# A change to a kernel

A Trainium2 kernel in raw Bass for eight cores. Each change is traced through the code before it is run; then its result is given, and at the end why.

## The inputs

From the reference program:

~~~python
kernel_name = 'mk_seq_postln_d1_jaxref_1024_6555d8'
def setup_inputs(seed: int = 0):
    np.random.seed(seed)
    _w = jnp.asarray
    def _L0_attn_setup():
        import jax, jax.numpy as jnp
        import numpy as np
        B, S, D, H = (2, 2048, 1024, 16)
        HD = D // H
        key = jax.random.key(seed)
        k1, k2, k3 = jax.random.split(key, 3)
        x = jax.random.normal(k1, (B, S, D), dtype=jnp.float32)
        c_attn_kernel = 0.02 * jax.random.normal(k2, (3 * D, D), dtype=jnp.float32)
        c_attn_bias = jnp.zeros((3 * D,), dtype=jnp.float32)
        c_proj_kernel = 0.02 * jax.random.normal(k3, (D, D), dtype=jnp.float32)
        c_proj_bias = jnp.zeros((D,), dtype=jnp.float32)
        return {'hidden_states': x, 'c_attn_kernel': c_attn_kernel, 'c_attn_bias': c_attn_bias, 'c_proj_kernel': c_proj_kernel, 'c_proj_bias': c_proj_bias}
    _L0_attn_in = _L0_attn_setup()
    def _L0_ffn_setup():
        import jax, jax.numpy as jnp
        import numpy as np
        N_EMBD = 1024
        N_STATE = 4096
        key = jax.random.key(seed)
        k_x, k_w1, k_b1, k_w2, k_b2 = jax.random.split(key, 5)
        x = jax.random.normal(k_x, (4, 2048, N_EMBD), dtype=jnp.float32)
        w1 = jax.random.normal(k_w1, (N_EMBD, N_STATE), dtype=jnp.float32) * (1.0 / np.sqrt(N_EMBD))
        b1 = jax.random.normal(k_b1, (N_STATE,), dtype=jnp.float32) * 0.02
        w2 = jax.random.normal(k_w2, (N_STATE, N_EMBD), dtype=jnp.float32) * (1.0 / np.sqrt(N_STATE))
        b2 = jax.random.normal(k_b2, (N_EMBD,), dtype=jnp.float32) * 0.02
        return {'x': x, 'w1': w1, 'b1': b1, 'w2': w2, 'b2': b2}
    _L0_ffn_in = _L0_ffn_setup()
    _d = {
        "L0_attn_hidden_states": _L0_attn_in["hidden_states"],
        "L0_attn_c_attn_kernel": _L0_attn_in["c_attn_kernel"],
        "L0_attn_c_attn_bias": _L0_attn_in["c_attn_bias"],
        "L0_attn_c_proj_kernel": _L0_attn_in["c_proj_kernel"],
        "L0_attn_c_proj_bias": _L0_attn_in["c_proj_bias"],
        "L0_ffn_w1": _L0_ffn_in["w1"],
        "L0_ffn_b1": _L0_ffn_in["b1"],
        "L0_ffn_w2": _L0_ffn_in["w2"],
        "L0_ffn_b2": _L0_ffn_in["b2"],
    }
    _x0 = _d["L0_attn_hidden_states"]
    _d["L0_attn_hidden_states"] = jax.random.normal(jax.random.fold_in(jax.random.key(seed), 1), (8, 4096, 1024), dtype=_x0.dtype)
    del _x0
    return _d
~~~

## The kernel

This version passes the check below. Parts that the changes do not touch are left out, as marked.

~~~python
import numpy as np
import ml_dtypes
from collections import deque
import concourse.bass as bass
import concourse.mybir as mybir
from concourse.bass_utils import run_bass_kernel_spmd
F32 = mybir.dt.float32
BF16 = mybir.dt.bfloat16
AF = mybir.ActivationFunctionType
ALU = mybir.AluOpType
AX = mybir.AxisListType
S = 4096
D = 1024
FF = 4096
NPAIR = 8
NG = 8
QB = 512
NKT = 32
TB = 256
NP = 7
NB = S // TB
EPS = 1e-5
HB = 2 * S + 32 * 260
HALF = 12
REST = 20
HA = 128 * HALF
LATE = 5
# ... lines 28 to 34 left out
UNITS = [(p, g, j) for p, g in BLOCKS for j in range(4 * g + 3)]
NU = len(UNITS)
ROUNDS = 2 * NB
XR = 5
# ... lines 39 to 44 left out
class Plan:
    def __init__(self):
        self.steps = []
        self.count = {}
        self.at = {}
        self.start_of = {}
        self.end_of = {}
        for i, (p, g, j) in enumerate(UNITS):
            if j == 0:
                self.start_of[p, g] = i
            self.end_of[p] = i
        self.late = self.start_of[LATE, 0]
        self.wa_next = 0
# ... lines 58 to 63 stand in the diff
        self.bank_free = [None, None]
        self.bank_next = 0
        self.bank_open = [False, False]
        self.sq_next = 0
# ... lines 68 to 70 left out
        self.wqk_done = {}
        self.wv_done = {}
# ... lines 73 to 84 left out
        self.loaded_at = {}
# ... lines 86 to 89 left out
        self.x2b_free = [None, None]
# ... lines 91 to 95 left out
    def tick(self, sem, *event, by=1):
        self.count[sem] = self.count.get(sem, 0) + by
        self.at[event] = (sem, self.count[sem])
    def step(self, *what):
        self.steps.append(what)
    def load(self, sem, *event):
        self.tick(sem, *event, by=16)
# ... lines 103 to 117 left out
    def bank(self, opens=False):
        i = self.bank_next
        if self.bank_open[i]:
            i = 1 - i
        self.bank_next = 1 - i
        self.bank_open[i] = opens
        return i
# ... lines 125 to 216 left out
    def qk_pairs(self, p, g):
        def part(n):
            def go():
                if n == 0:
                    self.bank_open[0] = self.bank_open[1] = True
                self.step("qkp", p, g, n, tuple(self.bank_free))
                if n == 7:
                    self.tick("bank_full", "qkh", p, g)
                if n == 15:
                    self.tick("bank_full", "qkf", p, g)
                    for qi in range(2):
                        self.tick("bank_out", "qk", p, qi, g)
                        self.bank_free[qi] = ("qk", p, qi, g)
                    for qi in range(2):
                        self.tick("squared", "sq", p, qi, g)
                    self.step("qkp_out", p, g, tuple(self.sq_free))
                    self.wqk_done[p] = ("qkf", p, g)
                    self.bank_open[0] = self.bank_open[1] = False
                    if g == NG - 1 and p + 2 < NPAIR:
                        self.load(f"wqk{p % 2}", "wqk", p + 2)
                        self.step("load_wqk", p + 2)
                    self.ready = self.now + 2
                return n == 7
            return go
        return self.paired(1.0, part)
    def norm_pair(self, p, g):
        def go():
            for qi in range(2):
                self.tick("bank_full", "sum", p, qi, g)
                self.step("sum", p, qi, g, qi, qi, self.bank_free[qi])
                self.sq_free[qi] = ("sum", p, qi, g)
                self.tick("bank_out", "max", p, qi, g)
                self.bank_free[qi] = ("max", p, qi, g)
            self.bound(p, g)
            self.ready = self.now + 2
        self.heads.add(go)
        return [(3.0, go)]
    def v_pairs(self, vp, a):
        def part(n):
            def go():
                if n == 0:
                    self.bank_open[0] = self.bank_open[1] = True
                self.step("vpp", vp, a, n, tuple(self.bank_free))
                if n == 7:
                    self.tick("bank_full", "vh", vp, a)
                if n == 15:
                    self.tick("bank_full", "vf", vp, a)
                    for b in range(2):
                        self.tick("bank_out", "v", vp, a + b)
                        self.bank_free[b] = ("v", vp, a + b)
                    self.wv_done[vp] = ("vf", vp, a)
                    self.bank_open[0] = self.bank_open[1] = False
                    if a == NKT - 2 and vp < 2:
                        self.load(f"wv{vp % 2}", "wv", vp + 2)
                        self.step("load_wv", vp + 2)
                    self.ready = self.now + 1
                return n == 7
            return go
        return self.paired(0.5, part)
    def add(self, steps, need, free):
        self.fill.extend((c, go, need, free) for c, go in steps)
    def defer(self, units, do):
        self.later.append((self.now + units, do))
# ... lines 280 to 283 left out
    def run_fill(self, i, upto=None):
# ... lines 285 to 296 left out
        while self.fill:
            c, go, need, free = self.fill[0]
# ... lines 299 to 333 left out
    def turn(self, k):
# ... lines 335 to 340 left out
        def stored():
            self.load(f"at{k % 4}", "attn", k)
            self.step("store_at", k)
        def there():
            self.turned_g = g
            self.next_at()
# ... lines 347 to 355 stand in the diff
        self.tick("scores", "scores", i)
        self.alternate[1] = True
    def exp(self, i):
# ... lines 359 to 365 left out
    def attention(self):
# ... lines 367 to 373 left out
        self.add(work, start_of[1, 0], 0)
        self.add(tail, start_of[1, 0], 2)
        tail, last_need, free = [], 0, start_of[1, 0]
        for need, (work, nxt) in early:
            if tail:
                self.add(work[:4] + tail, last_need, free)
                self.add(work[4:], need, free)
            else:
                self.add(work, need, free)
# ... lines 383 to 403 stand in the diff
            self.unit_starts(i)
            self.run_halves()
            if i + 1 < NU:
# ... lines 407 to 417 left out
            waiting.append(i)
            hold = 3 if UNITS[waiting[0]][2] == 0 and i + 1 < NU else 2
# ... lines 420 to 438 left out
        while self.turns:
            self.turn(self.turns.popleft()[1])
        self.run_later()
# ... lines 442 to 464 stand in the diff
        after.update({self.end_of[6] + 2 + 9 * c: 6 + c for c in range(3)})
        if i in after:
            self.load_wb(i)
    def load_wa(self, i, gap):
        c = self.wa_next
        if c in (0, 8) or i >= self.wa_at[c - 1] + gap:
            self.wa_next = c + 1
            self.wa_at[c] = i
            self.load(f"wa_{c}", "wa", c)
# ... lines 474 to 479 left out
    def load_x(self, m):
        n, c = divmod(m, 2)
        self.load(f"xr{m % XR}", "xr", n, c)
        self.step("load_x", n, c)
# ... lines 484 to 486 left out
        self.loaded_at[n] = self.now
# ... lines 488 to 493 left out
    def bias(self, n, c):
        self.tick("pooled", "bias", n, c)
        self.step("bias", n, c)
    def norm(self, n, c):
        for what in ("stats", "stats", "mean", "var"):
            self.tick("normed", what, n, c)
        self.tick("pooled", "rstd", n, c)
        self.tick("normed", "shift", n, c)
# ... lines 502 to 518 stand in the diff
        self.step("store", n, c)
        if m + XR < 2 * ROUNDS:
            if self.inside_attention:
                self.defer(5, lambda: self.load_x(m + XR))
            else:
                self.load_x(m + XR)
    def store_x2T(self, n):
        self.load(f"sx{at_place(n)}", "sx", n)
        self.step("store_x2T", n)
    def inside(self):
# ... lines 529 to 543 stand in the diff
        def part(k):
            def go():
                if k == 0:
                    self.bank_open[0] = self.bank_open[1] = True
                self.step("in_proj", n, c, k, tuple(self.bank_free))
                if k == 7:
                    self.tick("bank_full", "projh", n, c)
                if k == 15:
                    self.tick("bank_full", "projf", n, c)
                    for oh in range(2):
                        self.tick("bank_out", "y", n, c, oh)
                        self.bank_free[oh] = ("y", n, c, oh)
                    self.step("in_proj_out", n, c)
                    self.norm1(n, c)
                    self.bank_open[0] = self.bank_open[1] = False
                    self.ready = self.now + 2
                    if c == 1:
                        self.done_at["proj", n] = self.now
                        self.at_free[n] = ("projf", n, 1)
                        self.next_at()
                return k == 7
            return go
        return self.paired(1.0, part)
    def in_turn(self, n):
        out = []
        for c in range(2):
            def go(c=c):
                u = self.bank()
                self.tick("bank_full", "xturned", n, c)
                self.step("xturn", n, c, 4 + u, self.bank_free[u], self.x2t_free.get(n - 1), n - 1)
                self.x2b_free[c] = ("xturned", n, c)
                self.tick("bank_out", "x2T", n, c)
                self.bank_free[u] = ("x2T", n, c)
                if c == 1:
                    self.store_x2T(n)
                self.ready = self.now + 1
            self.heads.add(go)
            out.append((2.0, go))
        return out
    def in_f1(self, n):
        def go():
            for hc in range(HALF):
                self.step("in_f1", n, hc, self.bank_free[hc % 2])
                self.tick("f1_full", "f1", n, hc)
                self.tick("gelu", "gelu", n, hc)
                self.bank_free[hc % 2] = ("gelu", n, hc)
            self.x2t_free[n] = ("f1", n, HALF - 1)
            self.burst = 2
            return True
        self.heads.add(go)
        return [(0.0, go)]
    def in_f2(self, n, c):
        def part(k):
            def go():
                if k == 0:
                    self.bank_open[0] = self.bank_open[1] = True
                self.step("in_f2", n, c, k, tuple(self.bank_free))
                if k == HALF - 1:
                    self.tick("bank_full", "f2h", n, c)
                if k == 2 * HALF - 1:
                    self.tick("bank_full", "f2f", n, c)
                    for oh in range(2):
                        self.tick("bank_out", "acc", n, c, oh)
                        self.bank_free[oh] = ("acc", n, c, oh)
                    self.step("in_f2_out", n, c)
                    self.bank_open[0] = self.bank_open[1] = False
                    self.ready = self.now + 2
                    self.store(n, c)
                    if c == 1:
                        self.bias(n + 2, 0)
                        self.bias(n + 2, 1)
                return k == HALF - 1
            return go
        out = [(1.0, part(k)) for k in range(2 * HALF)]
        self.heads.add(out[0][1])
        return out
# ... lines 620 to 659 left out
        n, hc = BEHIND[ui]
# ... lines 661 to 672 left out
    def finish(self, n):
# ... lines 674 to 682 left out
    def ffn(self):
# ... lines 684 to 690 left out
        for ui, (n, hc) in enumerate(BEHIND):
            last = hidden(n) - 1
# ... lines 693 to 714 left out
            if hc == last:
                steps = self.proj_steps(n + 2) if n + 2 < NB else []
# ... lines 717 to 739 left out
class Queue:
# ... lines 741 to 745 left out
    def wait_ge(self, sem, value):
        if self.passed.get(sem, 0) >= value:
            return
        self.passed[sem] = value
        if not self.on_instruction:
            self.eng.wait_ge(sem, value)
            return
        if self.next and self.next[0] is not sem:
            self.eng.wait_ge(*self.next)
        self.next = (sem, value)
# ... lines 756 to 760 left out
def build_nc():
    nc = bass.Bass("TRN2", target_bir_lowering=False)
    def din(name, shape):
        return nc.dram_tensor(name, shape, F32, kind="ExternalInput").ap()
# ... lines 765 to 768 left out
    wp_d = din("wp", [D, D])
    w1_d = din("w1", [D, FF])
    w2_d = din("w2", [FF, D])
# ... lines 772 to 780 left out
    idb_d = nc.inline_tensor(np.eye(128, dtype=np.float32).astype(ml_dtypes.bfloat16), "idb")
# ... lines 782 to 785 left out
    idb = sb("idb_s", 128, BF16)
# ... lines 787 to 792 left out
    lnst = sb("lnst", 256, F32)
    cexp = sb("cexp", 4, F32)
    rden = sb("rden", 32, F32)
    bvb = sb("bvb", D, F32)
    bigA = sb("xT", 8 * S, BF16)
# ... lines 798 to 800 left out
    bigC = sb("work", 19968, BF16)
# ... lines 802 to 811 left out
    def cut(cols):
        a = bigC[:, c_at[0] : c_at[0] + cols]
# ... lines 814 to 816 left out
    pbuf = [cut(1024) for _ in range(NP)]
    attN = [cut(512) for _ in range(3)]
    attC = [cut(512) for _ in range(4)]
    sq = [cut(512) for _ in range(2)]
    both = c_at[0]
# ... lines 822 to 834 stand in the diff
    w1b += [va[1][:, 2560 * i : 2560 * i + 2560] for i in range(3)]
    w1b += [third[:, 2560 * i : 2560 * i + 2560] for i in range(3)]
    w2b = [bigB[:, 2048 * i : 2048 * i + 2048] for i in range(4)]
# ... lines 838 to 850 stand in the diff
        return PS[:, 512 * i : 512 * i + 512]
    plan = Plan()
    steps = plan.steps
    sems = {name: nc.alloc_semaphore("s_" + name) for name in plan.count}
    def at(*event):
        name, value = plan.at[event]
        return sems[name], value
    t, v, sc, gp, sy = nc.tensor, nc.vector, nc.scalar, nc.gpsimd, nc.sync
    end_values = ("values", NU - 1)
    def rows(n, c):
        return xbuf[(2 * n + c) % XR]
    def tensor_program():
        pe = Queue(t, True)
        def two_tiles(lhs0, rhs0, out0, lhs1, rhs1, out1, start, stop):
            x = t.matmul(out0, lhs0, rhs0, start=start, stop=stop, skip_group_check=True)
            y = t.matmul(out1, lhs1, rhs1, start=start, stop=stop, skip_group_check=True)
            return x, y
# ... lines 868 to 909 left out
        def half(i, swap, first, acc_free):
# ... lines 911 to 920 left out
            for jt, a0, q0 in tiles(g, j):
                for c in range(q0 // 128, 4):
                    for r in range(2):
                        h = r ^ swap
                        o = 130 * NKT * (p % 2) + 130 * jt + 65 * h
                        rows = slice(64 * r, 64 * r + 64)
# ... lines 927 to 933 left out
        for kind, *a in steps:
# ... lines 935 to 960 left out
            elif kind == "v":
                vp, ta, h, u, free = a
                if h == 0:
                    pe.wait_ge(*at(*free))
                    pe.wait_ge(*at("wv", vp))
# ... lines 966 to 971 left out
            elif kind == "qkp":
                p, g, n, free = a
                turned, fc = divmod(n, 8)
# ... lines 975 to 985 left out
                m, last = two_tiles(w[0:64, o0 : o0 + 128], xT[0:64, xs], bank(4 + qi0),
                                    w[64:128, o1 : o1 + 128], xT[64:128, xs], bank(4 + qi1), n == 0, n == 15)
                pe(m)
                if n in (7, 15):
                    last.then_inc(sems["bank_full"], 1)
            elif kind == "vpp":
                vp, ta, n, free = a
                turned, fc = divmod(n, 8)
                if n == 0:
                    pe.wait_ge(*at(*free[0]))
                    pe.wait_ge(*at(*free[1]))
                    pe.wait_ge(*at("wv", vp))
                    pe.wait_ge(*at("x", ta // 4) if ta > 3 else at("x", 0, 6))
                if n == 8:
                    pe.wait_ge(*at("vh", vp, ta))
                u0, u1 = (1, 0) if turned else (0, 1)
# ... lines 1002 to 1004 left out
                m, last = two_tiles(xT[0:64, c0 : c0 + 128], w[0:64, ws], bank(4 + u0)[:, 0:256],
# ... lines 1006 to 1008 left out
                if n in (7, 15):
                    last.then_inc(sems["bank_full"], 1)
            elif kind == "turn":
                k, u, free = a
                pb = bank(4 + u).bitcast(BF16)
                pe.wait_ge(*at("idb"))
# ... lines 1015 to 1019 left out
            elif kind == "between":
                pe.wait_ge(*at(*a[0]))
                pe(t.matmul(bank(4)[:, 0:128], ones, idb, start=True, stop=True))
            elif kind == "in_proj":
                n, c, k, free = a
                turned, f = divmod(k, 8)
                if k == 0:
                    pe.wait_ge(*at("wp"))
                    pe.wait_ge(*at("ar", n))
                    pe.wait_ge(*at(*free[0]))
                    pe.wait_ge(*at(*free[1]))
                if k == 8:
# ... lines 1032 to 1040 stand in the diff
            elif kind == "in_f1":
                n, hc, free = a
                if n == 0 and hc == 0:
                    for f in range(8):
                        pe.wait_ge(*at("wa", f))
                pe.wait_ge(*at("x2T", n, 1))
                pe.wait_ge(*at(*free))
                for f in range(8):
                    m = pe(t.matmul(bank(4 + hc % 2)[:, 0:TB], w1[0][f][:, 128 * hc : 128 * hc + 128], x2T[0][:, f, :],
                                    start=f == 0, stop=f == 7))
                m.then_inc(sems["f1_full"], 1)
# ... lines 1052 to 1059 stand in the diff
                if not turned and c == 0:
                    pe.wait_ge(*at("gelu", n, hc))
                if k == HALF:
# ... lines 1063 to 1069 stand in the diff
                pe(m)
                if k in (HALF - 1, 2 * HALF - 1):
                    last.then_inc(sems["bank_full"], 1)
            elif kind == "proj":
                n, c, oh, k, u, free = a
                if k == 0:
# ... lines 1076 to 1082 stand in the diff
                n, c, u, free, _, _ = a
                pb = bank(u).bitcast(BF16)
                pe.wait_ge(*at(*free))
# ... lines 1086 to 1092 stand in the diff
                n, hc = BEHIND[ui]
                if n == NB and hc == 0:
                    for f in range(8):
                        pe.wait_ge(*at("wb", wb_of[1, f]))
                pe.wait_ge(*at("x2T", n, 1))
                pe.wait_ge(*at(*free))
                for f in range(8):
                    m = pe(t.matmul(bank(4 + ui % 2)[:, 0:TB], w1[n // NB][f][:, 128 * hc : 128 * hc + 128],
                                    x2T[at_place(n)][:, f, :], start=f == 0, stop=f == 7))
                m.then_inc(sems["f1_full"], 1)
            elif kind == "f2":
                ui, = a
                n, hc = BEHIND[ui]
# ... lines 1106 to 1112 stand in the diff
                        pe.wait_ge(*at("exp", NU - 2 + c))
                    elif hc == 0:
                        pe.wait_ge(*at("acc", n - 1, c, oh))
                    m = pe(t.matmul(bank(k), hbuf[ui % 4][:, 128 * c : 128 * c + 128], w[:, 512 * oh : 512 * oh + 512],
                                    start=hc == 0, stop=hc == hidden(n) - 1))
                m.then_inc(sems["f2_done"], 1)
    def scalar_program():
        act = Queue(sc, True)
        for kind, *a in steps:
            if kind == "exp":
# ... lines 1123 to 1129 left out
                act(sc.activation(pb, ps, AF.Exp, bias=cb[:, 8 * p + g : 8 * p + g + 1], scale=0.125)).then_inc(
# ... lines 1131 to 1137 left out
            elif kind == "in_f1":
                n, hc, _ = a
# ... lines 1140 to 1142 left out
                act(sc.activation(h_in[hc], bank(4 + hc % 2)[:, 0:TB], AF.Gelu, bias=b1[:, hc : hc + 1])).then_inc(sems["gelu"], 1)
            elif kind == "f1":
                ui, _ = a
# ... lines 1146 to 1148 left out
                act(sc.activation(hbuf[ui % 4], bank(4 + ui % 2)[:, 0:TB], AF.Gelu, bias=b1[:, row : row + 1])).then_inc(
                    sems["gelu"], 1)
    def vector_program():
        dve = Queue(v, True)
        def set_up():
# ... lines 1154 to 1156 left out
            v.memset(cexp, -0.5).then_inc(sems["set"], 1)
            v.memset(sq[0], 0.0).then_inc(sems["set"], 1)
        def qk_out(p, qi, g, u):
            if g == 0 and p == 0:
                dve.wait_ge(*at("bqk"))
            if p in QK_FROM:
                dve.wait_ge(*at(*plan.q_done[QK_FROM[p]]))
            dve(v.tensor_scalar(qk[qi][p][:, QB * g : QB * g + QB], bank(4 + u),
                                bqk[:, 8 * qi + p : 8 * qi + p + 1], None, ALU.add)).then_inc(sems["bank_out"], 1)
# ... lines 1166 to 1175 left out
        def bound(p, g):
# ... lines 1177 to 1180 left out
            else:
                dve.wait_ge(*at("kmin", p, g - 1))
                dve(v.scalar_tensor_tensor(stat[:, m : m + 1], stat[:, kc : kc + 1], -0.0625, stat[:, m - 1 : m],
                                           ALU.mult, ALU.min)).then_inc(sems["bounds"], 1)
            dve.wait_ge(*at("max", p, 0, g))
            dve.wait_ge(*at("kmin", p, g))
            dve(v.scalar_tensor_tensor(cb[:, 8 * p + g : 8 * p + g + 1], stat[:, qc : qc + 1], -0.0625,
                                       stat[:, m : m + 1], ALU.mult, ALU.add)).then_inc(sems["bounds"], 1)
        def v_out(vp, a, src):
            if vp >= 2:
                dve.wait_ge(*at(*plan.q_done[2 * vp - 3]))
            dve.wait_ge(*at("bv") if vp else at("bv0"))
            dve(v.tensor_tensor(va5[vp % 2][:, a, :, :, 0:64], src.rearrange("p (q h c) -> p q h c", q=2, h=2),
                                bvb[:, 256 * vp : 256 * vp + 256].rearrange("p (q h c) -> p q h c", q=2, h=2),
                                ALU.add)).then_inc(sems["bank_out"], 1)
        def divide(k, i):
# ... lines 1197 to 1202 left out
            if k >= 3:
                dve.wait_ge(*at("turned", k - 3))
            dve.wait_ge(*at("recip", k))
# ... lines 1206 to 1212 stand in the diff
                dve(v.bn_stats(lnst[:, o + 6 * h : o + 6 * h + 6], y[:, 512 * h : 512 * h + 512])).then_inc(
                    sems["normed"], 1)
            dve.wait_ge(*at("stats", n, c))
            dve(v.bn_aggr(lnst[:, o + 12 : o + 14], lnst[:, o : o + 12])).then_inc(sems["normed"], 1)
            dve.wait_ge(*at("mean", n, c))
# ... lines 1218 to 1224 stand in the diff
            dve.wait_ge(*at("shift", n, c))
            return rows(n, c), lnst[:, o + 16 : o + 17], lnst[:, o + 17 : o + 18]
        def proj_out(n, c, oh, u):
            y = rows(n, c)[:, 512 * oh : 512 * oh + 512]
            dve.wait_ge(*at("bias", n, c))
            dve(v.tensor_tensor(y, bank(u), y, ALU.add)).then_inc(sems["bank_out"], 1)
        set_up()
        for kind, *a in steps:
# ... lines 1233 to 1247 left out
            elif kind == "qk" and a[3] == 7:
                p, qi, g, _, u, _ = a
                dve.wait_ge(*at("qkf", p, qi, g))
# ... lines 1251 to 1253 left out
            elif kind == "sum":
                p, qi, g, _, u, _ = a
                norm_max(p, qi, g, 4 + u)
            elif kind == "v" and a[2] == 3:
                vp, ta, _, u, _ = a
                dve.wait_ge(*at("vf", vp, ta))
                v_out(vp, ta, bank(4 + u)[:, 0:256])
            elif kind == "qkp_out":
                p, g, free = a
                dve.wait_ge(*at("qkf", p, g))
# ... lines 1264 to 1267 left out
            elif kind == "vpp" and a[2] == 15:
                vp, ta, _, _ = a
                dve.wait_ge(*at("vf", vp, ta))
# ... lines 1271 to 1285 left out
            elif kind == "turn":
                k, u, _ = a
                if k >= 4:
                    dve.wait_ge(*at("attn", k - 4))
                dve.wait_ge(*at("turned", k))
                dve(v.tensor_copy(attC[k % 4], bank(4 + u).bitcast(BF16)[:, 0:512])).then_inc(sems["bank_out"], 1)
            elif kind == "proj" and a[3] == 7:
                n, c, oh, _, u, _ = a
                dve.wait_ge(*at("projf", n, c, oh))
                proj_out(n, c, oh, u)
            elif kind == "in_proj_out":
                n, c = a
                dve.wait_ge(*at("projf", n, c))
                for oh in range(2):
                    proj_out(n, c, oh, 4 + oh)
            elif kind == "in_f2_out":
                n, c = a
                dve.wait_ge(*at("aff", n, c))
                dve.wait_ge(*at("f2f", n, c))
                for oh in range(2):
# ... lines 1306 to 1321 stand in the diff
                    dve.wait_ge(*at(*x2t_free))
                    dve.wait_ge(*at("sx", n0))
                dve.wait_ge(*at("xturned", n, c))
                dve(v.tensor_copy(x2T[at_place(n)][:, :, 128 * c : 128 * c + 128],
                                  bank(u).bitcast(BF16).rearrange("p (f c) -> p f c", f=8))).then_inc(
                    sems["bank_out"], 1)
            elif kind == "empty":
                n, = a
                dve.wait_ge(*at("f2", n, hidden(n) - 1))
                for c in range(2):
                    dve.wait_ge(*at("aff", n, c) if n < NB else at("b2", n, c))
                    for oh in range(2):
                        y = rows(n, c)[:, 512 * oh : 512 * oh + 512]
                        dve(v.tensor_tensor(y, bank(2 * c + oh), y, ALU.add)).then_inc(sems["f2_out"], 1)
            elif kind == "finish":
                n, = a
                for c in range(2):
                    stats(n, c)
                    y, scale, offset = shift(n, c)
                    dve(v.tensor_scalar(y, y, scale, offset, ALU.mult, ALU.add)).then_inc(sems["normed"], 1)
    def gpsimd_program():
        pool = Queue(gp, False)
        turns = [0]
        def in_turn(instruction):
            turns[0] += 1
            instruction.then_inc(sems["pooled"], 1)
# ... lines 1348 to 1353 stand in the diff
            if f % 4 == 0:
                gp.dma_start(out=wqk0[:, :, 128 * f : 128 * f + 512],
                             in_=wqk0_d[:, :, 128 * f : 128 * f + 512]).then_inc(sems[f"wqk0_{f}"], 16)
            gp.dma_start(out=xTv[:, f : f + 2, 0, :],
                         in_=xb_d[0][:, QB * f : QB * f + 2 * QB].rearrange("p (f c) -> p f c", f=2)).then_inc(
                sems[f"x0_{f}"], 16)
            if f % 4 == 0:
                gp.dma_start(out=wv[0][:, 256 * f : 256 * f + 1024],
                             in_=wv_d[0][:, 256 * f : 256 * f + 1024]).then_inc(sems[f"wv0_{f}"], 16)
        gp.dma_start(out=wqk[1], in_=wqk_d[1]).then_inc(sems["wqk1"], 16)
        for g in range(1, NG):
            gp.dma_start(out=xTv[:, :, g, :], in_=xb_d[g].rearrange("p (f c) -> p f c", f=8)).then_inc(
                sems[f"x{g}"], 16)
        gp.dma_start(out=wv[1], in_=wv_d[1]).then_inc(sems["wv1"], 16)
        for kind, *a in steps:
            if kind == "load_wqk":
                p, = a
                pool.wait_ge(*at(*plan.wqk_done[p - 2]))
                gp.dma_start(out=wqk[p % 2], in_=wqk_d[p]).then_inc(sems[f"wqk{p % 2}"], 16)
            elif kind == "load_wv":
                vp, = a
# ... lines 1375 to 1400 stand in the diff
                    pool.wait_ge(*at(*plan.q_done[5]))
                if c == 6:
                    pool.wait_ge(*at(*plan.q_done[6]))
                if c == 9:
                    pool.wait_ge(*at(*end_values))
                if c == 17:
                    pool.wait_ge(*at("turned", len(BLOCKS) - 1))
                if when[0] is None:
# ... lines 1409 to 1412 left out
                if which == 1:
                    gp.dma_start(out=w1b[k], in_=w1_d[128 * k : 128 * k + 128, HA:FF]).then_inc(sems[f"wb_{c}"], 16)
                else:
                    r = HA + 256 * k
                    gp.dma_start(out=w2b[k].rearrange("p (k c) -> p k c", k=2),
                                 in_=w2_d[r : r + 256, :].rearrange("(k p) c -> p k c", p=128)).then_inc(
                        sems[f"wb_{c}"], 16)
            elif kind == "bias" or kind == "add_b2":
                n = a[0]
                for c in (range(2) if kind == "add_b2" else (a[1],)):
                    pool.wait_ge(*at("xr", n, c))
# ... lines 1424 to 1437 stand in the diff
            r = TB * (n % NB) + 128 * c
            return dram[r : r + 128, :]
        def load_x(n, c):
            m = 2 * n + c
            if m >= XR:
                sp.wait_ge(*at("st", *divmod(m - XR, 2)))
            elif m == 0:
                sp.wait_ge(*at(*plan.q_done[LATE - 1]))
            if n >= NB:
                sp.wait_ge(*at("st", n - NB, c))
            sy.dma_start(out=xbuf[m % XR], in_=half(x_d if n < NB else y_d, n, c)).then_inc(sems[f"xr{m % XR}"], 16)
        def load_at(n, free):
            if n == INSIDE + 1:
                sp.wait_ge(*at(*end_values))
            if n == 0:
                sp.wait_ge(*at(*plan.wqk_done[NPAIR - 1]))
                sp.wait_ge(*at(*plan.wv_done[3]))
# ... lines 1455 to 1459 left out
            sy.dma_start(out=atb[at_place(n)], in_=attn_d[:, :, TB * n : TB * n + TB]).then_inc(
                sems[f"ar{at_place(n)}"], 16)
        def store(n, c):
            for oh in range(2):
                sp.wait_ge(*at("acc", n, c, oh))
            m = 2 * n + c
            sy.dma_start(out=half(y_d, n, c), in_=xbuf[m % XR]).then_inc(sems[f"st{m % XR}"], 16)
        def finish(n):
            for c in range(2):
                m = 2 * n + c
                sp.wait_ge(*at("out", n, c))
                sy.dma_start(out=half(out_d, n, c), in_=xbuf[m % XR]).then_inc(sems[f"st{m % XR}"], 16)
# ... lines 1472 to 1476 left out
        sy.dma_start(out=idb, in_=idb_d.ap()).then_inc(sems["idb"], 16)
# ... lines 1478 to 1480 left out
        for kind, *a in steps:
# ... lines 1482 to 1489 left out
            elif kind == "load_b2":
                sp.wait_ge(*at("bias", NB - 1, 1))
# ... lines 1492 to 1496 left out
            elif kind == "load_x2T":
# ... lines 1498 to 1501 left out
                sp.wait_ge(*at("sx", n - NB))
                sy.dma_start(out=x2T[at_place(n)], in_=x2t_d[n - NB].rearrange("p (f c) -> p f c", f=8)).then_inc(
# ... lines 1504 to 1506 left out
            elif kind == "store_x2T":
                n, = a
                for c in range(2):
                    sp.wait_ge(*at("x2T", n, c))
                sy.dma_start(out=x2t_d[n].rearrange("p (f c) -> p f c", f=8), in_=x2T[at_place(n)]).then_inc(
# ... lines 1512 to 1514 left out
        for m in range(XR):
            sp.wait_ge(sems[f"st{m}"], plan.count[f"st{m}"])
    with nc.Block() as blk:
        @blk.tensor
        def _(eng):
            tensor_program()
        @blk.scalar
        def _(eng):
            scalar_program()
        @blk.vector
        def _(eng):
            vector_program()
        @blk.gpsimd
        def _(eng):
            gpsimd_program()
        @blk.sync
        def _(eng):
# ... lines 1532 to 1553 left out
        maps.append(dict(shared, x=c(x[i]), xb=xb))
# ... lines 1555 to 1561 left out
~~~

## The check

Each version is built for the chip and then run in the instruction-level simulator with its race detector on. The run must end, and the outputs must be finite and agree with the reference within bounds. A version can fail by a data race, a semaphore race, a deadlock, NaN or inf, wrong values, a read of memory that it has not written, or a refusal by the build. The simulator fills memory that was never written with NaN and refuses most reads of bytes that still belong to an earlier tile.

## Change 1, to the kernel above

~~~diff
--- before.py
+++ after.py
@@ -58,6 +58,7 @@
         self.wa_at = {}
         self.wb_next = 0
         self.through = False
+        self.at_wp = []
         self.later = []
         self.inside_attention = True
         self.begun = None
@@ -347,9 +348,9 @@
         if p < LATE:
             stored()
         else:
-            self.defer(2, stored)
+            self.defer(5, stored)
         if p == NPAIR - 1:
-            self.defer(5, there)
+            self.defer(8, there)
     def scores(self, i):
         assert i < NP or ("values", i - NP) in self.at
         self.step("scores", i, self.slot_free.get(i))
@@ -383,21 +384,32 @@
             tail, last_need = nxt, need
         self.add(tail, last_need, 0)
         later = []
+        def need_of(p, g):
+            if p < LATE - 1:
+                return start_of[p, g]
+            if p == LATE - 1:
+                return start_of[p, 0] - 12 + 2 * g
+            return min(start_of[p, g], self.late - (110, 60, 6)[p - LATE] + 5 * g)
         for p, g in BLOCKS:
             if p > 1 or g > 3:
-                need = start_of[p, g]
-                if p == LATE - 1:
-                    need = start_of[p, 0] - 12 + 2 * g
-                elif p >= LATE:
-                    need = min(need, self.late - (110, 60, 6)[p - LATE] + 5 * g)
-                later.append((need, self.qk_pairs(p, g) + self.norm_pair(p, g),
+                later.append((need_of(p, g), 0, self.qk_pairs(p, g), self.norm_pair(p, g),
                               self.end_of[QK_FROM[p]] + 4 if p in QK_FROM else 0))
-                if p % 2 == 0:
-                    vs = [x for a in range(4 * g, 4 * g + 4, 2) for x in self.v_pairs(p // 2, a)]
-                    need = need + 4 * g if p < LATE else min(need, self.late - 7 + 5 * g)
-                    later.append((need, vs, self.end_of[p - 3] + 4 if p > 3 else 0))
-        for need, steps, free in sorted(later, key=lambda x: x[0]):
+        for vp in range(4):
+            for m in range(0 if vp else 8, 16):
+                g = m // 2
+                need = {0: start_of[0, g], 1: start_of[2, g],
+                        2: need_of(3 + m // 8, m % 8), 3: need_of(6 + m // 8, m % 8)}[vp]
+                later.append((need, 1 + m, self.v_pairs(vp, 2 * m), [], self.end_of[2 * vp - 3] + 4 if vp > 1 else 0))
+        norm = []
+        for need, _, steps, after, free in sorted(later, key=lambda x: x[:2]):
+            if after:
+                self.add(norm, need, 0)
+                norm = []
             self.add(steps, need, free)
+            if norm:
+                self.add(norm, need, 0)
+            norm = after
+        self.add(norm, start_of[NPAIR - 1, NG - 1], 0)
         waiting = deque()
         for i, (p, g, j) in enumerate(UNITS):
             self.run_later(i)
@@ -442,23 +454,26 @@
         self.inside_attention = False
     def unit_starts(self, i):
         qkf, vf = ("qkf", NPAIR - 1, NG - 1), ("vf", 3, NKT - 2)
-        if self.wa_next < 8 and ("qkf", NPAIR - 1, 2) in self.at and ("vf", 3, 10) in self.at:
+        if "wp" not in self.at_wp and ("qkf", NPAIR - 1, 1) in self.at and ("vf", 3, 6) in self.at:
+            self.at_wp.append("wp")
+            self.load("wp", "wp")
+            self.step("load_wp")
+        if self.wa_next < 8 and ("qkf", NPAIR - 1, 4) in self.at and ("vf", 3, 18) in self.at:
             self.load_wa(i, 3)
-        if not self.through and qkf in self.at and vf in self.at and self.wa_next >= 8:
+        if not self.through and qkf in self.at and vf in self.at:
             self.through = True
-            self.load("wp", "wp")
-            self.step("load_wp", i)
             self.load("bp", "bp")
             self.step("load_bp")
+        if i == self.late + 2:
+            for m in range(XR):
+                self.load_x(m)
         if self.through and self.begun is None and i >= self.late + 2:
             self.begun = i
-            for m in range(XR):
-                self.load_x(m)
             self.inside()
             self.next_at()
-        if self.through and 8 <= self.wa_next < 8 + HALF // 2 and self.begun is not None:
+        if self.through and 8 <= self.wa_next < 16 and self.begun is not None:
             self.load_wa(i, 4)
-        if self.begun is not None and i == self.begun + 8:
+        if self.begun is not None and i == self.begun + 5:
             for m in range(4):
                 self.bias(*divmod(m, 2))
         after = {self.end_of[5] + 2 + 5 * c: c for c in range(6)}
@@ -502,17 +517,9 @@
     def norm1(self, n, c):
         for what in ("stats", "stats", "mean", "var"):
             self.tick("normed", what, n, c)
-        self.tick("pooled", "rstd", n, c)
-        self.step("norm1", n, c)
-        def apply():
-            self.tick("normed", "shift", n, c)
-            self.tick("normed", "x2b", n, c)
-            self.tick("normed", "aff", n, c)
-            self.step("norm1_apply", n, c, self.x2b_free[c])
-        if self.inside_attention:
-            self.defer(2, apply)
-        else:
-            apply()
+        for what in ("rstd", "x2b", "aff"):
+            self.tick("pooled", what, n, c)
+        self.step("norm1", n, c, self.x2b_free[c])
     def store(self, n, c):
         m = 2 * n + c
         self.load(f"st{m % XR}", "st", n, c)
@@ -529,15 +536,15 @@
         need = NU + 2
         def proj(n):
             for c in range(2):
-                self.add(self.in_proj(n, c), need, lambda i: max(self.loaded_at.get(n, NU) + 8, self.begun + 10))
+                self.add(self.in_proj(n, c), need, lambda i: max(self.loaded_at.get(n, NU) + 8, self.begun + 8))
         def turn(n):
             self.add(self.in_turn(n), need, lambda i: self.done_at["proj", n] + 6)
         proj(0)
         turn(0)
         for n in range(INSIDE):
-            self.add(self.in_f1(n), need, lambda i: self.wa_at.get(7, NU) + 8)
+            self.add(self.in_f1(n), need, lambda i: self.wa_at.get(7, NU) + 5)
             proj(n + 1)
-            self.add(self.in_f2(n, 0), need, lambda i: self.wa_at.get(7 + HALF // 2, NU) + 8)
+            self.add(self.in_f2(n, 0), need, lambda i: self.wa_at.get(15, NU) + 4)
             turn(n + 1)
             self.add(self.in_f2(n, 1), need, 0)
     def in_proj(self, n, c):
@@ -822,13 +829,14 @@
     wqk = [cut(2048) for _ in range(2)]
     wv = [cut(2048) for _ in range(2)]
     xTf = bigA.rearrange("p (f c) -> p f c", f=8)
-    w1a = [bigA[:, S * f : S * f + HA] for f in range(8)]
-    w2a = [bigA[:, S * c + HA : S * c + HA + 2048] for c in range(HALF // 2)]
-    x2b = bigA[:, S * 6 + HA : S * 6 + HA + 2048]
-    h_in = [bigA[:, S * 7 + HA + TB * i : S * 7 + HA + TB * i + TB] for i in range(8)]
+    wpT = xTf[:, :, 0:1024]
+    w1a = [xTf[:, f, 1024 : 1024 + HA] for f in range(8)]
+    w2a = [bigC[:, both + 1024 * k : both + 1024 * k + 1024] for k in range(8)]
+    w2a += [xTf[:, k, 3072:4096] for k in range(HALF - 8)]
+    x2b = [xTf[:, 4 + c, 3072:4096] for c in range(2)]
+    h_in = [xTf[:, 6 + i // 4, 3072 + TB * (i % 4) : 3072 + TB * (i % 4) + TB] for i in range(8)]
     hbuf = [sq[i // 2][:, TB * (i % 2) : TB * (i % 2) + TB] for i in range(4)]
     h_in += hbuf
-    wpT = bigC[:, both : both + 8192]
     xbuf = [bigB[:, HB + 2048 * i : HB + 2048 * i + 2048].bitcast(F32) for i in range(4)]
     xbuf.append(va[0][:, 0:2048].bitcast(F32))
     w1b = [va[0][:, 2048 + 2560 * i : 4608 + 2560 * i] for i in range(2)]
@@ -838,13 +846,13 @@
     w2b += [fourth[:, 2048 * i : 2048 * i + 2048] for i in range(4)]
     w2b += [bigC[:, 0:2048], bigC[:, 6144:8192]]
     w1 = [w1a, w1b]
-    w2 = [w2a, w2b]
+    w2 = [w2a, [w2b[k // 2][:, 1024 * (k % 2) : 1024 * (k % 2) + 1024] for k in range(REST)]]
     wb_order = [(2, c) for c in range(4)] + [(1, f) for f in (0, 1, 5, 6, 7)]
     wb_order += [(1, f) for f in (2, 3, 4)] + [(2, c) for c in range(4, 10)]
     wb_of = {x: i for i, x in enumerate(wb_order)}
-    x2T = [xTf[:, :, HA + 2048 : HA + 2048 + TB],
+    x2T = [xTf[:, :, 1024 + HA : 1024 + HA + TB],
            bigC[:, 2048:4096].rearrange("p (f c) -> p f c", f=8)]
-    atb = [xTf[:, :, HA + 2048 + TB : HA + 2048 + 2 * TB],
+    atb = [xTf[:, :, 1024 + HA + TB : 1024 + HA + 2 * TB],
            bigC[:, 4096:6144].rearrange("p (f c) -> p f c", f=8)]
     PS = nc.alloc_psum_tensor("ps", [128, 4096], F32).ap()
     def bank(i):
@@ -1032,9 +1040,9 @@
                     pe.wait_ge(*at("projh", n, c))
                 u0, u1 = (1, 0) if turned else (0, 1)
                 ts = slice(128 * c, 128 * c + 128)
-                w0, w1_ = 1024 * f + 512 * u0, 1024 * f + 512 * u1
-                m, last = two_tiles(atb[0][0:64, f, ts], wpT[0:64, w0 : w0 + 512], bank(4 + u0),
-                                    atb[0][64:128, f, ts], wpT[64:128, w1_ : w1_ + 512], bank(4 + u1), k == 0, k == 15)
+                w0, w1_ = 512 * u0, 512 * u1
+                m, last = two_tiles(atb[0][0:64, f, ts], wpT[0:64, f, w0 : w0 + 512], bank(4 + u0),
+                                    atb[0][64:128, f, ts], wpT[64:128, f, w1_ : w1_ + 512], bank(4 + u1), k == 0, k == 15)
                 pe(m)
                 if k in (7, 15):
                     last.then_inc(sems["bank_full"], 1)
@@ -1052,8 +1060,8 @@
             elif kind == "in_f2":
                 n, c, k, free = a
                 turned, hc = divmod(k, HALF)
-                if n == 0 and c == 0 and not turned and hc % 2 == 0:
-                    pe.wait_ge(*at("wa", 8 + hc // 2))
+                if n == 0 and c == 0 and not turned:
+                    pe.wait_ge(*at("wa", 8 + (hc // 2 if hc < 8 else hc - 4)))
                 if k == 0:
                     pe.wait_ge(*at(*free[0]))
                     pe.wait_ge(*at(*free[1]))
@@ -1063,7 +1071,7 @@
                     pe.wait_ge(*at("f2h", n, c))
                 u0, u1 = (1, 0) if turned else (0, 1)
                 hs = slice(128 * c, 128 * c + 128)
-                w = w2[0][hc // 2][:, 1024 * (hc % 2) : 1024 * (hc % 2) + 1024]
+                w = w2[0][hc]
                 m, last = two_tiles(h_in[hc][0:64, hs], w[0:64, 512 * u0 : 512 * u0 + 512], bank(4 + u0),
                                     h_in[hc][64:128, hs], w[64:128, 512 * u1 : 512 * u1 + 512], bank(4 + u1),
                                     k == 0, k == 2 * HALF - 1)
@@ -1076,7 +1084,7 @@
                     pe.wait_ge(*at(*free))
                     pe.wait_ge(*at("ar", n))
                 m = pe(t.matmul(bank(u), atb[at_place(n)][:, k, 128 * c : 128 * c + 128],
-                                wpT[:, 1024 * k + 512 * oh : 1024 * k + 512 * oh + 512], start=k == 0, stop=k == 7))
+                                wpT[:, k, 512 * oh : 512 * oh + 512], start=k == 0, stop=k == 7))
                 if k == 7:
                     m.then_inc(sems["bank_full"], 1)
             elif kind == "xturn":
@@ -1086,7 +1094,7 @@
                 pe.wait_ge(*at("x2b", n, c))
                 for f in range(8):
                     m = pe(t.transpose(pb[:, 128 * f : 128 * f + 128],
-                                       x2b[:, 1024 * c + 128 * f : 1024 * c + 128 * f + 128], idb))
+                                       x2b[c][:, 128 * f : 128 * f + 128], idb))
                 m.then_inc(sems["bank_full"], 1)
             elif kind == "f1":
                 ui, free = a
@@ -1106,7 +1114,7 @@
                 if n == NB and hc % 2 == 0:
                     pe.wait_ge(*at("wb", wb_of[2, hc // 2]))
                 pe.wait_ge(*at("gelu", n, hc))
-                w = w2[n // NB][hc // 2][:, 1024 * (hc % 2) : 1024 * (hc % 2) + 1024]
+                w = w2[n // NB][hc]
                 for k in range(4):
                     c, oh = divmod(k, 2)
                     if ui == 0:
@@ -1206,7 +1214,7 @@
             dve(v.tensor_tensor(attN[n].rearrange("p (q h e) -> p h q e", q=4, h=2), acc[:, :, :, 0:64],
                                 r.broadcast_to([128, 2, 4, 64]), ALU.mult)).then_inc(sems["bank_out"], 1)
         def stats(n, c):
-            o = 64 * (n // NB) + 32 * c
+            o = 128 * (n // NB) + 64 * (n % 2) + 32 * c
             y = rows(n, c)
             for h in range(2):
                 dve.wait_ge(*at("acc" if n >= NB else "y", n, c, h))
@@ -1218,7 +1226,7 @@
             dve(v.tensor_scalar_add(lnst[:, o + 14 : o + 15], lnst[:, o + 13 : o + 14], EPS)).then_inc(
                 sems["normed"], 1)
         def shift(n, c):
-            o = 64 * (n // NB) + 32 * c
+            o = 128 * (n // NB) + 64 * (n % 2) + 32 * c
             dve.wait_ge(*at("rstd", n, c))
             dve(v.scalar_tensor_tensor(lnst[:, o + 17 : o + 18], lnst[:, o + 12 : o + 13], -1.0,
                                        lnst[:, o + 16 : o + 17], ALU.mult, ALU.mult)).then_inc(sems["normed"], 1)
@@ -1306,16 +1314,7 @@
                     y = rows(n, c)[:, 512 * oh : 512 * oh + 512]
                     dve(v.tensor_tensor(y, bank(4 + oh), y, ALU.add)).then_inc(sems["bank_out"], 1)
             elif kind == "norm1":
-                stats(*a)
-            elif kind == "norm1_apply":
-                n, c, x2b_free = a
-                y, scale, offset = shift(n, c)
-                if x2b_free:
-                    dve.wait_ge(*at(*x2b_free))
-                dve(v.tensor_scalar(x2b[:, 1024 * c : 1024 * c + 1024], y, scale, offset, ALU.mult, ALU.add)).then_inc(
-                    sems["normed"], 1)
-                dve.wait_ge(*at("x2b", n, c))
-                dve(v.tensor_scalar(y, y, scale, offset, ALU.mult, ALU.add)).then_inc(sems["normed"], 1)
+                stats(*a[:2])
             elif kind == "xturn":
                 n, c, u, _, x2t_free, n0 = a
                 if x2t_free:
@@ -1348,6 +1347,12 @@
         def last_done():
             if turns[0]:
                 pool.wait_ge(sems["pooled"], turns[0])
+        def rstd(n, c):
+            o = 128 * (n // NB) + 64 * (n % 2) + 32 * c
+            pool.wait_ge(*at("cexp"))
+            pool.wait_ge(*at("var", n, c))
+            last_done()
+            in_turn(gp.tensor_tensor(lnst[:, o + 16 : o + 17], lnst[:, o + 14 : o + 15], cexp[:, 0:1], ALU.pow))
         wqk0 = wqk[0].rearrange("p (i c) -> p i c", i=2)
         wqk0_d = wqk_d[0].rearrange("p (i c) -> p i c", i=2)
         for f in range(0, 8, 2):
@@ -1375,26 +1380,28 @@
                 pool.wait_ge(*at(*plan.wv_done[vp - 2]))
                 gp.dma_start(out=wv[vp % 2], in_=wv_d[vp]).then_inc(sems[f"wv{vp % 2}"], 16)
             elif kind == "load_wp":
-                pool.wait_ge(*at(*plan.wqk_done[NPAIR - 1]))
-                pool.wait_ge(*at(*plan.wv_done[3]))
-                gp.dma_start(out=wpT.rearrange("p (k c) -> p k c", k=8),
-                             in_=wp_d.rearrange("(k p) c -> p k c", p=128)).then_inc(sems["wp"], 16)
+                pool.wait_ge(*at("qkf", NPAIR - 1, 1))
+                pool.wait_ge(*at("vf", 3, 6))
+                gp.dma_start(out=wpT, in_=wp_d.rearrange("(k p) c -> p k c", p=128)).then_inc(sems["wp"], 16)
             elif kind == "load_wa":
                 c, i = a
                 if c == 0:
-                    pool.wait_ge(*at("qkf", NPAIR - 1, 2))
-                    pool.wait_ge(*at("vf", 3, 10))
+                    pool.wait_ge(*at("qkf", NPAIR - 1, 4))
+                    pool.wait_ge(*at("vf", 3, 18))
                 if c == 8:
                     pool.wait_ge(*at(*plan.wqk_done[NPAIR - 1]))
                     pool.wait_ge(*at(*plan.wv_done[3]))
                 pool.wait_ge(*at("scores", i))
                 if c < 8:
                     gp.dma_start(out=w1a[c], in_=w1_d[128 * c : 128 * c + 128, 0:HA]).then_inc(sems[f"wa_{c}"], 16)
-                else:
-                    r = 256 * (c - 8)
-                    gp.dma_start(out=w2a[c - 8].rearrange("p (k c) -> p k c", k=2),
+                elif c < 12:
+                    r, o = 256 * (c - 8), both + 2048 * (c - 8)
+                    gp.dma_start(out=bigC[:, o : o + 2048].rearrange("p (k c) -> p k c", k=2),
                                  in_=w2_d[r : r + 256, :].rearrange("(k p) c -> p k c", p=128)).then_inc(
                         sems[f"wa_{c}"], 16)
+                else:
+                    r = 128 * (c - 4)
+                    gp.dma_start(out=w2a[c - 4], in_=w2_d[r : r + 128, :]).then_inc(sems[f"wa_{c}"], 16)
             elif kind == "load_wb":
                 c, *when = a
                 if c == 0:
@@ -1424,14 +1431,21 @@
                     pool.wait_ge(*at("bp" if kind == "bias" else "b2"))
                     last_done()
                     in_turn(gp.tensor_tensor(rows(n, c), rows(n, c), bvb, ALU.add))
-            elif kind == "norm1" or kind == "finish":
-                n = a[0]
-                for c in (range(2) if kind == "finish" else (a[1],)):
-                    o = 64 * (n // NB) + 32 * c
-                    pool.wait_ge(*at("cexp"))
-                    pool.wait_ge(*at("var", n, c))
-                    last_done()
-                    in_turn(gp.tensor_tensor(lnst[:, o + 16 : o + 17], lnst[:, o + 14 : o + 15], cexp[:, 0:1], ALU.pow))
+            elif kind == "norm1":
+                n, c, x2b_free = a
+                rstd(n, c)
+                o, y = 64 * (n % 2) + 32 * c, rows(n, c)
+                if x2b_free:
+                    pool.wait_ge(*at(*x2b_free))
+                last_done()
+                in_turn(gp.tensor_scalar(x2b[c], y, lnst[:, o + 12 : o + 13], lnst[:, o + 16 : o + 17],
+                                         ALU.subtract, ALU.mult))
+                last_done()
+                in_turn(gp.tensor_scalar(y, y, lnst[:, o + 12 : o + 13], lnst[:, o + 16 : o + 17],
+                                         ALU.subtract, ALU.mult))
+            elif kind == "finish":
+                for c in range(2):
+                    rstd(a[0], c)
     def sync_program():
         sp = Queue(sy, False)
         def half(dram, n, c):
~~~

### Trace

1. Inventory, in diff order.
   - `at_wp` list added; `store_at` and `there` deferrals become 5 and 8.
   - The later fill list is rebuilt. Norm steps trail by one entry, and `v_pairs` are scheduled by `m`.
   - `load_wp` moves earlier, `load_x` moves to `late + 2`, `wa` grows to 16 chunks, and the first biases move to `begun + 5`.
   - `norm1` ticks three `pooled` events in place of one `pooled` and three `normed`.
   - `wpT` moves to `bigA`; `w2a` splits over `bigC` and `bigA`; `x2b`, `h_in`, `x2T` and `atb` move.
   - Matmul operands follow the views; `lnst` offsets gain `64 * (n % 2)`; normalisation moves from DVE to Pool.

2. Space in `bigA`, per `f` row of 4096. `wpT` takes 0..1023, `w1a` 1024..2559, `x2T` 2560..2815 and `atb` 2816..3071. Columns 3072..4095 hold `w2a[8..11]` on rows 0..3, `x2b` on rows 4 and 5, and `h_in` on rows 6 and 7 (4 × 256 each). Nothing overlaps. In `bigC`, `both` = 7168 + 1536 + 2048 + 1024 = 11776, and 8 × 1024 more ends at 19968, the exact width. The old `wpT` occupied the same 8192 columns.

3. Does the early `wp` DMA overwrite x still to be read? It waits for `("qkf", 7, 1)` and `("vf", 3, 6)`. QK block 1 ends at token 1023, and V tiles 6 and 7 end there too. A remaining reader of those tokens would have to be later in the sorted list. Pair 7 has need `late - 6 + 5g`, pair 6 ends at `late - 25`, and pair 5 at `late - 75`. `vp` 3 with `m` = 3 is at `late - 45`; later `m` use tokens from 1024 up. `vp` 2 and pair 4 use `start_of[4, 0] - 12 + 2g`. No later entry reads tokens 0..1023. The Trainium skill's TensorE page says matmuls complete in program order, so the cumulative `bank_full` count covers the earlier reads.

4. `w1a` waits for `("qkf", 7, 4)` and `("vf", 3, 18)`. Both reach token 2559, and `w1a` ends at column 2559. The boundary is exact and safe. Everything above 2560 follows `wqk_done[7]` and `wv_done[3]`: `load_at` n = 0 waits for them, `load_wa` c = 8 waits for them, and `x2b`, `x2T` and `h_in` descend from the projection that reads `atb`.

5. `wa` indices. Chunks 8..11 carry `w2` rows 0..1023, two slices each; chunk 12 starts at row 128 × 8 = 1024, and chunk 15 at 128 × 11. The consumer waits for `8 + hc // 2` up to hc = 7, then hc = 8 gives 12 and hc = 11 gives 15. `load_wa` runs while `wa_next < 16`, so all sixteen semaphores exist. If `wa_next` reaches 8 in the first test, the second test can load chunk 8 in the same unit, but only with `through` set, so both events it waits for exist. `w2b` has 4 + 4 + 2 = 10 blocks, giving the 20 half-blocks of `REST`.

6. `load_x` at `late + 2`, before `through`. Slots in `bigB` and `va[0][:, 0:2048]` may still serve pair 4. The sync queue's m = 0 load waits for `q_done[LATE - 1]`, and the other four follow that wait. Columns 0..2047 of `va[0]` lie inside the first 130 × 32 = 4160, pair 4's half. `vp` 2 writes those before pair 4 is done, and `vp` 3 writes `va[1]`. This closes.

7. Pool counters. The plan orders `rstd`, `x2b`, `aff`; the Pool branch issues `pow`, the subtract-multiply to `x2b[c]`, then the one in place on `y`, each through `in_turn`. DVE's `stats` gives two `stats`, one `mean` and one `var`, matching the four remaining `normed` ticks. `finish` still pairs `rstd` on Pool with `shift` on DVE. Counts agree.

8. Pool operands. All are in SBUF: fp32 `y`, fp32 [128, 1] mean and rstd, bf16 or fp32 output. The mean is read at `o + 12`, written by `bn_aggr`; `rstd` waits for `var`, a later tick on the same semaphore. `last_done` separates `pow` from its reader and the `x2b` read of `y` from the in-place write. `(y - mean) * rstd` equals the removed scale and offset form.

9. Can DVE reuse `lnst` while Pool reads it? Offsets reach 128 + 64 + 32 + 17 = 241, within 256. Item n + 2 returns to n's columns. Its `bn_stats` follows `proj_out`, which waits for `bias(n + 2)`. Inside attention that bias is planned after `in_f2(n, 1)`, hence after both `aff` ticks of n, and `last_done` makes it complete later. The old columns were shared by every n; the two-way split holds.

10. `x2b` reuse: Pool waits for `x2b_free[c]`, set by `xturn`. The fill order is proj 0, turn 0, f1 0, proj 1, f2, turn 1, so turn n is planned before norm1 of n + 1 captures the value. `in_f2_out` waits for `aff` before adding onto `y`.

11. Trailing norm. For pair 2, the order is qk(2, g), `vp` 1 with m = 2g, then norm at the same need. Pair 3 pairs with `vp` 2, pair 0 with `vp` 0. For (1, 4) no V entry shares the need, so its norm carries `start_of[0, 5]`, 19 units after `start_of[1, 4]`. Does `exp` for (1, 4, 0) then wait on a PE sum queued behind values that await that exp? That would be a hang. What decides it is `run_fill(i, upto=None)` and the lines after `if i + 1 < NU`, which are left out; `upto` suggests forcing the queue up to a required event. Printed lines do not establish a failure. In every case a norm precedes the next qk, so `sq` is released in order.

12. V deadlines. `vp` 2 with m = 15 has need `start_of[4, 0] + 2`, earlier than the old +30. `vp` 3 with m < 8 has needs up to `late - 25`. `wv` reloads still fire at a = 30 of `vp` 0 and 1, before `vp` 2 and 3 begin.

13. Weighing: layouts, counts and waits close. The riskiest new access is the early `wp` write into `xT`, closed by `pool.wait_ge(*at("qkf", NPAIR - 1, 1))` and its `("vf", 3, 6)` companion. The residual doubt is the pair 1 norm need, a possible hang resting on unseen lines. The forecast is a pass.

Verdict before the run: it passes the check (chance of passing: 66 in 100).

### Result

The version passed the check. It also gave the right result on a Trainium2 chip.

## Why change 1 passed

A near version failed with a data race:

~~~text
RaceCondition: Single-core race (core 0)
WRITE(lnst) without proper synchronization with prior op READ(lnst) which is Pool instruction #54, but this WRITE is only synchronized with Pool instructions through #53.
Prior Instruction I-35411 :  PL TensorScalarPtr out=[dt.float32@qkv_set+9280:[[16512, 128], [1, 1024]]] in=[dt.float32@qkv_set+9280:[[16512, 128], [1, 1024]], dt.float32@lnst_set+44:[[256, 128], [1, 1]], dt.float32@lnst_set+48:[[256, 128], [1, 1]]] op0=AluOpType.subtract reverse0=False op1=AluOpType.mult reverse1=False apply_transpose=False is_tensor_scalar_addr=False is_scalar_tensor_tensor=False is_tensor_tensor_scan=False negate_second_output=False  update:S[s_pooled]++1
[cut]
~~~

From that version to this one:

~~~diff
--- before.py
+++ after.py
@@ -1215,5 +1215,5 @@
                                 r.broadcast_to([128, 2, 4, 64]), ALU.mult)).then_inc(sems["bank_out"], 1)
         def stats(n, c):
-            o = 64 * (n // NB) + 32 * c
+            o = 128 * (n // NB) + 64 * (n % 2) + 32 * c
             y = rows(n, c)
             for h in range(2):
@@ -1227,5 +1227,5 @@
                 sems["normed"], 1)
         def shift(n, c):
-            o = 64 * (n // NB) + 32 * c
+            o = 128 * (n // NB) + 64 * (n % 2) + 32 * c
             dve.wait_ge(*at("rstd", n, c))
             dve(v.scalar_tensor_tensor(lnst[:, o + 17 : o + 18], lnst[:, o + 12 : o + 13], -1.0,
@@ -1349,5 +1349,5 @@
                 pool.wait_ge(sems["pooled"], turns[0])
         def rstd(n, c):
-            o = 64 * (n // NB) + 32 * c
+            o = 128 * (n // NB) + 64 * (n % 2) + 32 * c
             pool.wait_ge(*at("cexp"))
             pool.wait_ge(*at("var", n, c))
@@ -1435,5 +1435,5 @@
                 n, c, x2b_free = a
                 rstd(n, c)
-                o, y = 32 * c, rows(n, c)
+                o, y = 64 * (n % 2) + 32 * c, rows(n, c)
                 if x2b_free:
                     pool.wait_ge(*at(*x2b_free))
~~~

The riskiest place is `lnst`. The change moves the last reads of mean and rstd to Pool, while DVE still writes the mean through `bn_aggr`; rstd is written by Pool's own `pow`. In the kernel before, DVE itself applied scale and offset and waited for `rstd` first.

The near version kept `64 * (n // NB) + 32 * c`, so consecutive n shared columns. Its message names Pool #54, reading `lnst` at 44 and 48 (c = 1: 32 + 12, 32 + 16), in place on `qkv_set+9280`, which fits slot 1, (n, c) = (0, 1). The writer is not named; likely it is `bn_aggr` of (1, 1), writing 44 and 45. The first four biases are planned together, so `bias(1, 1)` precedes that read and does not order it. DVE's x2T copy waits for `xturned`, which waits for `x2b`: likely #53. The wait for `aff` stands in `in_f2_out`, planned after proj 1.

`o = 128 * (n // NB) + 64 * (n % 2) + 32 * c`, with `64 * (n % 2) + 32 * c` in `norm1`, gives n and n + 1 separate columns. Reuse by n + 2 inside attention follows `in_f2_out(n, c)`, which waits for `aff`. The rule, from the message and the code: a DVE write needs a wait covering the last Pool read. The pass with the race detector on agrees.

The trace in hindsight. Step 9 decided it: it asked whether DVE reuses `lnst` under a Pool read and closed it through `bias(n + 2)`, planned after `in_f2(n, 1)`. It did not show why one set of columns would fail.

False in step 9: "The old columns were shared by every n". The old offset was `64 * (n // NB) + 32 * c`, so n below 16 and n from 16 up had separate columns; sharing was within a phase.

False in step 3: "`vp` 2 and pair 4 use `start_of[4, 0] - 12 + 2g`". For `vp` 2 that holds only from m = 8 on; below it `need_of(3 + m // 8, m % 8)` gives `start_of[3, m]`, and the tokens 0..1023 in question belong to m = 0..3.

Step 11 rested on left-out lines, both the body of `run_fill` and the order of `BLOCKS` behind "19 units after"; the pass settles its hang doubt for this version. Step 2 takes the `cut` offsets to start at 0, which is not printed.

To carry over. When a reader moves from the writer's own engine to another, find the wait that covers the last moved read before the next write of those bytes, and count how many iterations may run before that wait.
